# A change to a kernel

A Trainium2 kernel in raw Bass. Each change is traced through the code before it is run; then its result is given, and at the end why.

## The inputs

The reference program's inputs, by name, type and shape:

~~~text
L0_attn_x: float32 [4, 512, 512]
L0_attn_in_proj_w: float32 [2048, 512]
L0_attn_conv_w: float32 [1024, 4]
L0_attn_conv_b: float32 [1024]
L0_attn_x_proj_w: float32 [1296, 1024]
L0_attn_dt_proj_w: float32 [16, 16]
L0_attn_dt_proj_b: float32 [16]
L0_attn_A_log: float32 [16]
L0_attn_D: float32 [16]
L0_attn_out_proj_w: float32 [512, 1024]
L0_ffn_Wr: float32 [16, 512]
L0_ffn_br: float32 [16]
L0_ffn_W1: float32 [2048, 512]
L0_ffn_W2: float32 [512, 2048]
L1_attn_w_qkv: float32 [1536, 512]
L1_attn_w_proj: float32 [512, 512]
L1_attn_b_proj: float32 [512]
L1_ffn_Wg: float32 [8, 512, 512]
L1_ffn_Wu: float32 [8, 512, 512]
L1_ffn_Wd: float32 [8, 512, 512]
L1_ffn_Ga: float32 [2, 512, 64]
L1_ffn_Gb: float32 [2, 64, 512]
L1_ffn_Ua: float32 [2, 512, 64]
L1_ffn_Ub: float32 [2, 64, 512]
L1_ffn_Da: float32 [2, 512, 64]
L1_ffn_Db: float32 [2, 64, 512]
L1_ffn_Wr: float32 [512, 8]
L1_ffn_temperature: float32 [1]
~~~

## The kernel

This version passes the check below. Parts that the changes do not touch are left out, as marked.

~~~python
import math
from contextlib import ExitStack
import concourse.bass as bass
from concourse import mybir
F32 = mybir.dt.float32
F32R = mybir.dt.float32r
ALU = mybir.AluOpType
ACT = mybir.ActivationFunctionType
AX_X = mybir.AxisListType.X
P = 128
NB, SEQ, DM = 4, 512, 512
TOK = NB * SEQ
NCH = TOK // P
CPB = SEQ // P
# ... lines 15 to 19 left out
TAPS = 4
# ... lines 21 to 27 left out
    def sb(self, name, shape, dt=F32):
        return self.ctx.enter_context(self.nc.sbuf_tensor(f"{self.tag}_{name}", shape, dt))
    def ps(self, name, shape):
        return self.ctx.enter_context(self.nc.psum_tensor(f"{self.tag}_{name}", shape, F32))
    def sem(self, name):
        self.sems.append(self.nc.alloc_semaphore(f"{self.tag}_{name}"))
        return self.sems[-1]
# ... lines 35 to 41 left out
        self.eng, self.sem, self.per, self.base, self.k = eng, sem, per, 0, 0
# ... lines 43 to 60 left out
def in_proj(nc, t, ident, pre, x0, wdt, per_head):
    with ExitStack() as ctx:
        k = Kit(nc, ctx, "in")
        MT = 2 * IT
        GRP = 4
# ... lines 66 to 76 left out
        acc = k.ps("acc", [P, 4, 512])
# ... lines 78 to 195 left out
        def _(act):
# ... lines 197 to 206 left out
            def batch(b, first):
                for j in range(IT):
# ... lines 209 to 211 left out
                    nc.scalar.activation(conv[:, j % 2], acc[:, 2 * j % 4], ACT.Identity,
                                         bias=cb[:, j:j + 1], scale=cw[:, j, TAPS - 1:TAPS]).then_inc(s_c, 1)
# ... lines 214 to 221 left out
                    nc.scalar.activation(out_z[:, j % 2], acc[:, 2 * j % 4 + 1], ACT.Silu).then_inc(s_zo, 1)
# ... lines 223 to 283 left out
def inverse_deviation(nc, pool, mv, rstd, const, s_mv, s_eps, s_rstd, n):
    pool.wait_ge(s_mv, n)
    nc.gpsimd.tensor_tensor(rstd, mv[:, 1:2], const[:, 0:1], ALU.add).then_inc(s_eps, 1)
    pool.wait_ge(s_eps, n)
    nc.gpsimd.tensor_tensor(rstd, rstd, const[:, 1:2], ALU.pow).then_inc(s_rstd, 1)
# ... lines 289 to 293 left out
def ssd_phase(nc, t, ident, pre, x0, wdt, per_head):
    with ExitStack() as ctx:
# ... lines 296 to 311 left out
        rr = k.sb("rr", [P, DM])
# ... lines 313 to 333 left out
        rstd, const = k.sb("rstd", [P, 1]), k.sb("const", [P, 2])
# ... lines 335 to 345 left out
        s_const, s_tri = k.sem("constants_ready"), k.sem("triangles_ready")
# ... lines 347 to 384 left out
        def _(sp):
# ... lines 386 to 399 left out
            def step(g, slot, turn, first, left):
# ... lines 401 to 407 left out
                if not first:
                    sp.wait_ge(s_x1, g)
                    sp.dma_start(t["x1"][bass.ds(g * P - P, P), :], rr[:]).then_inc(s_out, 16)
# ... lines 411 to 415 left out
            sp.dma_start(t["x1"][TOK - P:TOK, :], rr[:]).then_inc(s_out, 16)
            sp.wait_ge(s_out, 16 * NCH)
        @block.gpsimd
        def _(pool):
            nc.gpsimd.memset(ones[:], 1.0).then_inc(s_const, 1)
            nc.gpsimd.memset(a_rep[:], 0.0).then_inc(s_const, 1)
            nc.gpsimd.memset(keep[:], 1.0).then_inc(s_const, 1)
            nc.gpsimd.memset(const[:, 0:1], EPS).then_inc(s_const, 1)
            nc.gpsimd.memset(const[:, 1:2], -0.5).then_inc(s_const, 1)
            pool.wait_ge(s_const, 3)
# ... lines 426 to 429 left out
            nc.gpsimd.memset(keep[:, CPB - 1::CPB], 0.0).then_inc(s_const, 1)
            nc.gpsimd.memset(state[:], 0.0).then_inc(s_const, 1)
            pool.wait_ge(s_const, 7)
# ... lines 433 to 469 left out
        def _(act):
# ... lines 471 to 486 left out
            def sums(c, first=False):
# ... lines 488 to 495 left out
                nc.scalar.activation(d_lhs[:], raw(c_two[:]), ACT.Identity, bias=PLUS, scale=MINUS).then_inc(s_dl, 1)
            def clamp(c, first=False):
# ... lines 498 to 502 left out
                nc.scalar.activation(decay[:].rearrange("p h l -> p (h l)"), pd[:].rearrange("p q n -> p (q n)"),
                                     ACT.Relu, scale=-1.0).then_inc(s_rel, 1)
            def decay_exp(c):
                act.wait_ge(s_rel, c + 1)
                nc.scalar.activation(decay[:], decay[:], ACT.Exp, scale=-1.0).then_inc(s_dec, 1)
# ... lines 508 to 552 left out
        def _(pe):
# ... lines 554 to 594 left out
            def step(g, slot, turn, first, left):
                if first:
                    pe.wait_ge(s_const, 7)
# ... lines 598 to 660 left out
            for kt in range(IT):
# ... lines 662 to 668 left out
                if kt == 4:
                    pe.wait_ge(s_tri, 2)
                    pe.wait_ge(s_const, 7)
# ... lines 672 to 675 left out
        def _(dve):
# ... lines 677 to 684 left out
            def masks():
# ... lines 686 to 694 left out
                dve.wait_ge(s_const, 7)
# ... lines 696 to 772 left out
            def residual_sum(g, first=False):
# ... lines 774 to 777 left out
                tt(rr[:], pc[:], res[:], ALU.add).then_inc(s_rr, 1)
# ... lines 779 to 781 left out
            def normalize(g):
                dve.wait_ge(s_rstd, g + 1)
                ts(rr[:], rr[:], mv[:, 0:1], rstd[:], ALU.subtract, ALU.mult).then_inc(s_x1, 1)
# ... lines 785 to 829 left out
def inverse_deviations(nc, pool, mv, rstd, minus_half, s_eps, s_rstd, n):
    nc.gpsimd.tensor_scalar(rstd, mv[:, :, 1], EPS, None, ALU.add).then_inc(s_eps, 1)
    pool.wait_ge(s_eps, n)
    nc.gpsimd.tensor_tensor(rstd, rstd, minus_half, ALU.pow).then_inc(s_rstd, 1)
def ffn_phase(nc, t, ident, acc, gated, w_qkv=None):
    with ExitStack() as ctx:
# ... lines 836 to 838 left out
        NE = 8 if gated else 16
# ... lines 840 to 857 left out
        GRP = CPB
        lg, pr, sel, gold = (k.sb(n, [P, GRP, NE]) for n in ("lg", "pr", "sel", "gold"))
# ... lines 860 to 862 left out
        stats, mv, rstd = k.sb("stats", [P, CPB, 6]), k.sb("mv", [P, CPB, 2]), k.sb("rstd", [P, CPB])
# ... lines 864 to 877 left out
        s_lg, s_lgc = k.sem("logits_summed"), k.sem("logits_copied")
        s_lgT, s_wts = k.sem("logits_turned"), k.sem("logits_on_tokens")
# ... lines 880 to 893 left out
        def _(sp):
# ... lines 895 to 901 left out
            if not gated:
                for c in range(CPB):
                    sp.dma_start(acc[:, c], t["x1"][c * P:(c + 1) * P, :]).then_inc(s_x0[c], 16)
            sp.dma_start(rw_raw[:], t[TAG + "router"]).then_inc(s_small, 16)
# ... lines 906 to 908 left out
            sp.dma_start(up_raw[:], t[TAG + "up"][0]).then_inc(s_lu, 16)
# ... lines 910 to 912 left out
            sp.wait_ge(s_wts, 1)
# ... lines 914 to 933 left out
            if gated:
                for ch in range(NCH):
                    sp.wait_ge(s_norm, ch + 1)
                    sp.dma_start(t["out"][ch // CPB, bass.ts(ch % CPB, P)], acc[:, ch]).then_inc(s_out, 16)
# ... lines 938 to 965 left out
        def _(act):
            def turned_logits(b):
                act.wait_ge(s_lg, b + 1)
# ... lines 969 to 1015 left out
            def router_functions(n, part):
                if not gated and part == 0:
                    act.wait_ge(s_z, n + 1)
                    nc.scalar.activation(pr[:], lg[:], ACT.Exp).then_inc(s_e, 1)
                if gated and part == 0:
                    act.wait_ge(s_z, 2 * n + 1)
                    nc.scalar.activation(pr[:], lg[:], ACT.Sigmoid).then_inc(s_e, 1)
                if gated and part == 1:
                    act.wait_ge(s_z, 2 * n + 2)
                    nc.scalar.activation(sel[:], lg[:], ACT.Exp, scale=-1 / 0.1).then_inc(s_e, 1)
                    nc.scalar.activation(pr[:], lg[:], ACT.Exp, scale=-1 / 0.3).then_inc(s_e, 1)
# ... lines 1027 to 1032 left out
        def _(pe):
            def logits(b):
                pe.wait_ge(s_rwlo, 1)
                pe.wait_ge(s_xlo, b * KT + KT)
                for kt in range(KT):
                    x = bass.ts(b, SEQ)
                    pe.matmul(pu[0:2 * NE, b], rw[:, kt], xc_hi[:, kt, x], start=kt == 0, stop=False)
                    ins = pe.matmul(pu[0:NE, b], rw[:, kt, 0:NE], xc_lo[:, kt, x], start=False, stop=kt == KT - 1)
                ins.then_inc(s_lg, 1)
# ... lines 1042 to 1062 left out
            ins.then_inc(s_wts, 1)
            def merge(e, i, before):
                if i == 0:
                    pe.wait_ge(s_lora, 64 * e + 64)
                    pe.wait_ge(s_lgc, 1)
# ... lines 1068 to 1112 left out
        def _(dve):
# ... lines 1114 to 1141 left out
            dve.wait_ge(s_wts, 1)
            parts = pd[:, 0, 0:NCH * 2 * NE].rearrange("p (c e) -> p c e", c=NCH)
            link(nc.vector.tensor_copy(wts[:], parts[:, :, 0:NE]))
            tt_(wts[:], wts[:], parts[:, :, NE:2 * NE], ALU.add).then_inc(s_lgc, 1)
            dve.wait_ge(s_lgc, 1)
# ... lines 1147 to 1155 left out
            def router_blocks(n, part):
                w = wts[:, n * GRP:(n + 1) * GRP]
                if part == 0:
                    link(tt_(w, w, rb[:].unsqueeze(1).broadcast_to([P, GRP, NE]), ALU.add))
                    link(red(sum1[:], w, AX_X, ALU.max))
                    tt_(lg[:], w, over(sum1[:], NE), ALU.subtract).then_inc(s_z, 1)
# ... lines 1162 to 1172 left out
            def router_golden(n, part):
                w = wts[:, n * GRP:(n + 1) * GRP]
                if part == 0:
                    if n == 0:
                        link(nc.vector.reciprocal(rb[:], rb[:]))
                    ts(lg[:], w, rb[:], None, ALU.mult).then_inc(s_z, 1)
                if part == 1:
# ... lines 1180 to 1185 left out
                    tt_(lg[:], lg[:], cmp1[:, :, 0], ALU.max).then_inc(s_z, 1)
# ... lines 1187 to 1192 left out
                if part == 3:
# ... lines 1194 to 1202 left out
                    link(tt_(gold[:], gold[:], over(sum2[:], NE), ALU.mult))
                    link(tt_(gold[:], gold[:], sel[:], ALU.add))
                    inverse_of_sum(gold[:])
                    for unit_, expert, size in ORDER:
                        link(tt_(w[:, :, unit_:unit_ + size], gold[:, :, expert:expert + size],
                                 over(sum1[:], size), ALU.mult))
# ... lines 1209 to 1212 left out
            def add_down(m, f, tt, u, stats_after=False):
                for c in range(CPB):
# ... lines 1215 to 1220 left out
                    stt(out=acc[:, ch], in0=pd[:, c], scalar=w, in1=acc[:, ch],
                        op0=ALU.mult, op1=ALU.add).then_inc(s_acc, 1)
                    if stats_after:
# ... lines 1224 to 1226 left out
                        nc.vector.bn_stats(stats[:, c], acc[:, ch]).then_inc(s_bn, 1)
            def finish(n, part):
                if part == 0:
# ... lines 1230 to 1232 left out
                    for c in range(CPB):
                        nc.vector.bn_stats(stats[:, c], acc[:, n * CPB + c]).then_inc(s_bn, 1)
# ... lines 1235 to 1240 left out
                if part >= 2:
                    for c in (2 * part - 4, 2 * part - 3):
                        ch = n * CPB + c
                        ts(acc[:, ch], acc[:, ch], mv[:, c, 0:1], rstd[:, c:c + 1], ALU.subtract,
# ... lines 1245 to 1289 left out
    return pe.matmul(out, ll, rh, start=False, stop=True, skip_group_check=True)
class Map:
# ... lines 1292 to 1299 stand in the diff
        k = Kit(nc, ctx, "attn")
        AH, AD = 16, 32
# ... lines 1302 to 1308 left out
        NE, R = 8, 64
        SLOTS = 2 * NE
        PC = 2 * CPB
        GOLD_C, GOLD_LO, GOLD_HI = 0.36787944117144233, 0.5 - 0.28768207245178085, 0.5
        ORDER = ((0, 2, 3), (3, 0, 2), (5, 5, 3))
        LORA = (6, 7, 8, 9)
        MERGING, TURNING, SCORING, RANKING = (5, 6, 7, 8), 10, 11, 12
# ... lines 1316 to 1323 stand in the diff
        wq_hi, wq_lo = (at_a.sb(n, [P, KT, 3 * DM], F32R) for n in ("wq_hi", "wq_lo"))
        wp_hi, wp_lo = (at_a.sb(n, [P, KT, DM], F32R) for n in ("wp_hi", "wp_lo"))
        qT = at_a.sb("qT", [P, CPB, G, P])
        ax_hi, ax_lo = (at_a.sb(n, [P, KT, P], F32R) for n in ("x_hi", "x_lo"))
        aq = at_a.sb("q", [P, DM])
        vo = at_a.sb("vo", [P, G, VW])
        kk = at_a.sb("k", [P, DM])
        o = at_a.sb("o", [P, G, HG, AD])
        o_hi, o_lo = (at_a.sb(n, [P, KT, P], F32R) for n in ("o_hi", "o_lo"))
        bd = at_a.sb("bd", [P, G, OW])
        bias = at_a.sb("bias", [P, DM])
        rr = at_a.sb("rr", [P, DM])
# ... lines 1336 to 1342 stand in the diff
        part_b = lambda m, n, i: m.sb(f"{n}{i}", [P, 2, SEQ], F32R)
        s3 = at_m.sb("s3", [P, 2, 2, P])
        for i in range(7):
            a_hi[i] = part_a(at_m, "a_hi", i)
        for i in range(7):
            b_hi[i], b_lo[i] = part_b(at_m, "b_hi", i), part_b(at_m, "b_lo", i)
        dn_lo = at_m.sb("dn_lo", [P, 2, 2, DM], F32R)
        h_hi, h_lo = (at_m.sb(n, [P, 2, 2 * SEQ], F32R) for n in ("h_hi", "h_lo"))
# ... lines 1351 to 1360 stand in the diff
        xr = at_m.sb("xr", [P, KT, 2 * SEQ])
        up_raw = at_m.sb("up_raw", [P, 2, 2, 2, KT, P])
        for i in range(7):
            a_lo[i] = part_a(at_m, "a_lo", i)
        wts = at_m.sb("wts", [P, NCH, NE])
        rw_raw = at_m.sb("rw_raw", [P, KT, NE])
# ... lines 1367 to 1373 stand in the diff
        scratch = up_raw[:, 1].rearrange("p i m k c -> p (i m k c)")
        first_cmp = [scratch[:, i * DM:(i + 1) * DM].rearrange("p (c i j) -> p c i j", c=PC, i=NE) for i in (0, 1)]
        first_log = [scratch[0:2 * NE, i * DM:(i + 1) * DM] for i in (2, 3)]
# ... lines 1377 to 1382 left out
        pt, pq, pk, pv = (k.ps(n, [P, 512]) for n in ("pt", "pq", "pk", "pv"))
        pvk, po = k.ps("pvk", [P, 2, 512]), k.ps("po", [P, 2, 512])
        X, Y, Z = (lambda i: pvk[:, i]), (lambda i: (pt, pk)[i][:]), (lambda i: po[:, i])
        ring_bank = (pv, pq)
# ... lines 1387 to 1389 left out
        s_const = k.sem("attn_constants_ready")
# ... lines 1391 to 1397 left out
        s_o, s_od = k.sem("out_summed"), k.sem("out_ready")
        s_oT, s_ohi, s_olo = k.sem("out_transposed"), k.sem("out_hi_ready"), k.sem("out_lo_ready")
# ... lines 1400 to 1405 stand in the diff
        s_ld = k.sem("down_loaded")
        s_lora = k.sem("lora_loaded")
        s_mst = k.sem("merged_stored")
        s_mem = k.sem("constants_ready")
        s_et, s_xr = k.sem("x_turned"), k.sem("x_turned_ready")
        s_lg, s_lgc, s_lgt, s_wts = (k.sem(n) for n in ("logits_summed", "logits_copied", "logits_on_tokens",
# ... lines 1412 to 1444 left out
        at = lambda n, *which: isinstance(n, int) and n in which
# ... lines 1446 to 1459 left out
        def _(sp):
            sp.dma_start(bias[:], t["proj_b"]).then_inc(s_bias, 16)
# ... lines 1462 to 1477 left out
            for n in range(2 * SLOTS):
# ... lines 1479 to 1498 left out
                if n == SLOTS + 1:
                    for ch in range(PC):
                        sp.wait_ge(s_norm, ch + 1)
                        sp.dma_start(t["out"][ch // CPB, bass.ts(ch % CPB, P)], acc[:, ch]).then_inc(s_out, 16)
            for ch in range(PC, NCH):
                sp.wait_ge(s_norm, ch + 1)
                sp.dma_start(t["out"][ch // CPB, bass.ts(ch % CPB, P)], acc[:, ch]).then_inc(s_out, 16)
            sp.wait_ge(s_out, 16 * NCH)
        @block.gpsimd
        def _(pool):
            nc.gpsimd.memset(vo[:, :, P:VW], 1.0).then_inc(s_vones, 1)
# ... lines 1510 to 1519 stand in the diff
            nc.gpsimd.memset(lower[:], 1.0).then_inc(s_mem, 1)
            pool.wait_ge(s_mem, 2)
            nc.gpsimd.affine_select(out=lower[:], in_=lower[:], compare_op=ALU.is_ge, fill=0.0, base=-1,
                                    pattern=[[1, NE], [-1, NE]], channel_multiplier=0).then_inc(s_mem, 1)
            def with_bias(n):
                pool.wait_ge(s_xT, n + 1)
# ... lines 1526 to 1531 stand in the diff
                if part == 0:
                    pool.wait_ge(s_lu[par], 16 * turn + 16)
# ... lines 1534 to 1551 left out
            def x_sums(pair, part):
                b11, b12, b21, b22 = (block_b(kh, b) for kh in range(2) for b in range(2))
                if part == 0:
                    if pair == 0:
                        pool.wait_ge(s_xr, PC)
                    pool.wait_ge(s_blo, 7 * pair + 1)
                    tt(b11, b12, b11, ALU.subtract).then_inc(s_bsum, 1)
                if part == 1:
                    pool.wait_ge(s_blo, 7 * pair + 3)
                    tt(b11, b22, b11, ALU.subtract).then_inc(s_bsum, 1)
# ... lines 1562 to 1567 stand in the diff
            def hidden_low(n, tile):
                (m, b), src = tile, {(0, 0): c_t[0][:, 0], (1, 0): c_t[1][:, 0], (1, 1): c_t[2][:, 0],
                                     (0, 1): c_last[:]}[tile]
# ... lines 1571 to 1573 left out
            def deviations(pair):
                pool.wait_ge(s_mv, PC * pair + PC)
                nc.gpsimd.tensor_scalar(rstd[:], mv[:, :, 1], EPS, None, ALU.add).then_inc(s_eps, 1)
                pool.wait_ge(s_eps, pair + 1)
                nc.gpsimd.tensor_tensor(rstd[:, 0:CPB], rstd[:, 0:CPB], minus_half[:], ALU.pow)
                nc.gpsimd.tensor_tensor(rstd[:, CPB:PC], rstd[:, CPB:PC], minus_half[:], ALU.pow).then_inc(s_rstd, 1)
            def slot(n, u, s):
# ... lines 1581 to 1587 left out
                if at(n, SLOTS - 1):
                    x_sums(1, 0)
# ... lines 1590 to 1592 left out
                if at(n, SLOTS - 1):
                    x_sums(1, 1)
# ... lines 1595 to 1600 stand in the diff
                if n >= CPB and n != NCH - 1:
                    deviation(n - CPB)
                if n == 2 * CPB - 1:
                    weight_sums(0, 0, 0, 0)
                if n == 2 * CPB:
                    weight_sums(0, 0, 0, 1)
# ... lines 1607 to 1617 stand in the diff
            hidden_low(LAST, (0, 1))
            deviations(1)
        @block.scalar
        def _(act):
            def cut_x(n):
# ... lines 1623 to 1625 left out
                nc.scalar.activation(ax_hi[:].rearrange("p k n -> p (k n)"), pt[:], ACT.Copy).then_inc(s_xhi, 1)
            def cut_out(m):
# ... lines 1628 to 1633 stand in the diff
                nc.scalar.activation(xr[:, :, bass.ts(ch, P)], pt[:].rearrange("p (k n) -> p k n", k=KT),
                                     ACT.Copy).then_inc(s_xr, 1)
            def logits_copy(b):
                rows = 2 * NE if b == 0 else NE
                act.wait_ge(s_lg, b + 1)
                nc.scalar.activation(first_log[b][0:rows], pt[0:rows], ACT.Copy).then_inc(s_lgc, 1)
            def chunk(n):
# ... lines 1641 to 1643 left out
                    act.wait_ge(s_qT, n)
                nc.scalar.activation(aq[:], pq[:], ACT.Relu).then_inc(s_qr, 1)
# ... lines 1646 to 1653 stand in the diff
                nc.scalar.activation(kk[:], pk[:], ACT.Relu).then_inc(s_kr, 1)
                act.wait_ge(s_qT, n + 1)
                if m >= 0:
                    act.wait_ge(s_o, m + 1)
                nc.scalar.activation(qT[:, n % CPB].rearrange("p g n -> p (g n)"), pq[:], ACT.Copy).then_inc(s_qTc, 1)
                if len(turns) > 1:
# ... lines 1660 to 1665 stand in the diff
                    act.wait_ge(s_w, 16)
                    nc.scalar.activation(wp_hi[:], wp_raw[:], ACT.Copy).then_inc(s_whi, 1)
# ... lines 1668 to 1683 left out
            def x_high(pair, q):
# ... lines 1685 to 1690 left out
                elif q == 0:
                    act.wait_ge(s_xr, CPB)
# ... lines 1693 to 1697 left out
                elif q == 6:
                    act.wait_ge(s_xr, PC)
# ... lines 1700 to 1724 left out
            def router_functions(pair, part):
                if part == 0:
                    act.wait_ge(s_z, 2 * pair + 1)
                    nc.scalar.activation(pr[:], lg[:], ACT.Sigmoid).then_inc(s_e, 1)
                if part == 1:
                    act.wait_ge(s_z, 2 * pair + 2)
                    nc.scalar.activation(sel[:], lg[:], ACT.Exp, scale=-1 / 0.1).then_inc(s_e, 1)
                    nc.scalar.activation(pr[:], lg[:], ACT.Exp, scale=-1 / 0.3).then_inc(s_e, 1)
# ... lines 1733 to 1736 left out
            def slot(n, u, s):
# ... lines 1738 to 1750 left out
                if at(n, SLOTS - 1):
                    x_high(1, 0)
# ... lines 1753 to 1758 stand in the diff
                    following(0, 1, 2, 3)
                if at(n, RANKING):
                    router_functions(1, 0)
# ... lines 1762 to 1775 left out
                if at(n, RANKING):
                    router_functions(1, 1)
# ... lines 1778 to 1790 left out
            for n in range(NCH):
# ... lines 1792 to 1801 left out
                    up_high(0, 0, 0, 2)
                    up_high(0, 0, 0, 3)
# ... lines 1804 to 1822 stand in the diff
        @block.tensor
        def _(pe):
            pe.sem_inc(s_oT, 1)
            pe.sem_inc(s_p, 1)
            def turn_x(n):
                if n:
                    pe.wait_ge(s_xlo, n)
                for kt in range(KT):
                    ins = pe.transpose(pt[:, bass.ts(kt, P)], acc[:, n, bass.ts(kt, P)], ident[:])
                ins.then_inc(s_xT, 1)
            def ahead_x(i):
                ch = sum(AHEAD.values(), ())[i]
                if i:
                    pe.wait_ge(s_xr, i)
                pe.wait_ge(s_ln, ch + 2)
                for kt in range(KT):
                    ins = pe.transpose(pt[:, bass.ts(kt, P)], acc[:, ch, bass.ts(kt, P)], ident[:])
                ins.then_inc(s_et, 1)
            def qkv(i, sem, cut_first):
                if cut_first:
                    pe.wait_ge(s_wlo, i + 2)
                for kt in range(KT):
                    ins = product(pe, (pq, pk, pv)[i][:], (ax_hi[:, kt], ax_lo[:, kt]),
# ... lines 1846 to 1848 left out
            def turn_q(n):
                pe.wait_ge(s_qr, n + 1)
                for g in range(G):
                    ins = pe.transpose(pq[:, bass.ts(g, P)], aq[:, bass.ts(g, P)], ident[:])
# ... lines 1853 to 1860 left out
            def attend(m):
                pe.wait_ge(s_od, m + 1)
                for g in range(G):
                    ins = pe.matmul(po[:, g // 2, (g % 2) * 256:(g % 2) * 256 + OW], qT[:, m % CPB, g], bd[:, g],
                                    start=True, stop=True)
                ins.then_inc(s_o, 1)
# ... lines 1867 to 1877 left out
            class Ring:
                def __init__(self):
                    self.base, self.off = 0, 0
                def enter(self, n):
                    self.base, self.off = ring_of(n), 0
                    self.odd = self.base % 2 if isinstance(self.base, int) else 1
# ... lines 1884 to 1887 left out
            ring = Ring()
            def up(n, q, i):
                bank, first = ((X, True), (Y, True), (X, False), (Z, True), (X, False), (Z, False), (X, False))[q]
                if i == 0:
                    pe.wait_ge(s_alo, 7 * n + q + 1)
                    if q == 1 and at(n, 0):
                        pe.wait_ge(s_lgt, 1)
                    if at(n, 0, SLOTS):
                        pe.wait_ge(s_blo, 7 * (n // SLOTS) + B_TURN[q])
                sem, count = ((s_silu, 4 * n) if i == 0 else (s_h, 4 * n), (s_c11, 2 * n - 1 + i), (s_e1, 2 * n + 1 + i),
                              (s_c21, 2 * n - 1 + i), (s_u2, 2 * n + 1 + i), (s_c22, 2 * n + 1 + i),
                              (s_u4, 2 * n + 1 + i))[q]
                reach(pe, sem, count)
                for kt in range(2):
                    ins = accumulate(pe, bank(i), (a_hi[q][:, i, kt], a_lo[q][:, i, kt]),
                                     (b_hi[q][:, kt], b_lo[q][:, kt]), first and kt == 0)
                ins.then_inc(s_up, 1)
            def down(n, par, c):
# ... lines 1906 to 1912 left out
                bank = ring.bank()
# ... lines 1914 to 1917 left out
            def merge(n, j):
                e, s = (n - LORA[0]) // 2, n % 2
                bank = ring.bank()
# ... lines 1921 to 1933 left out
            def turn(j):
                bank = ring.bank()
                if j == 0:
                    pe.wait_ge(s_ln, NCH + 1)
                for c in range(CPB):
                    ins = pe.transpose(bank[:, bass.ts(c, P)], acc[:, PC + (j // KT) * CPB + c, bass.ts(j % KT, P)], ident[:])
                ins.then_inc(s_ring, 1)
            def logits(bank, b):
                for kt in range(KT):
                    ins = pe.matmul(bank[0:NE], rw_raw[:, kt], xr[:, kt, bass.ts(b, SEQ)], start=kt == 0, stop=kt == KT - 1)
                return ins
# ... lines 1945 to 1950 left out
            def turn_logits(bank, log_t, parts=False):
                for c in range(PC):
                    w = 2 * NE if parts and c < CPB else NE
                    ins = pe.transpose(bank[:, c * 2 * NE:c * 2 * NE + w], log_t[c // CPB][0:w, bass.ts(c % CPB, P)],
                                       ident[0:w, 0:w])
                return ins
            def extras(n, c):
# ... lines 1958 to 1962 left out
                if at(n, SCORING) and c < 2:
                    if c == 0:
                        pe.wait_ge(s_free, ring_of(SCORING))
                    logits(ring.bank(), c).then_inc(s_ring, 1)
                if at(n, SCORING) and c == 2:
                    pe.wait_ge(s_free, ring_of(SCORING) + 3)
                    turn_logits(ring.bank(), log_t).then_inc(s_ring, 1)
            def slot(n, u, s):
                ring.enter(n)
                for q in range(7):
                    for i in range(2):
                        if not (at(n, 0) and (q, i) in FIRST):
                            up(n, q, i)
# ... lines 1976 to 1979 left out
            def chunk(n):
# ... lines 1981 to 1986 left out
                if m >= 0:
                    if c == 0:
                        pe.wait_ge(s_bd, b)
                    attend(m)
                    pe.wait_ge(s_olo, m + 1)
# ... lines 1992 to 2001 stand in the diff
                turn_q(n)
# ... lines 2003 to 2015 stand in the diff
                    pe.wait_ge(s_vr, n)
                qkv(2, s_v, n == 0)
# ... lines 2018 to 2020 left out
                if n < NCH - 1:
                    if turns:
# ... lines 2023 to 2028 stand in the diff
                if n == 0:
                    pe.wait_ge(s_vones, 1)
                add_vk(n, c)
                if m >= 0:
                    if n == CPB:
                        pe.wait_ge(s_wlo, 5)
                    project(m, pv)
            turn_x(0)
            for n in range(NCH):
# ... lines 2038 to 2053 stand in the diff
            ring.enter(LAST + 1)
            for c in range(PC):
                down(LAST, LAST % 2, c)
        @block.vector
        def _(dve):
            division = Chain(dve, c_div, 2)
            flat = lambda ap: ap.rearrange("p k n -> p (k n)")
            for sem in (s_od, s_olo, s_pa, s_ln):
                dve.sem_inc(sem, 1)
            def low_x(n):
                dve.wait_ge(s_xhi, n + 1)
                tt_(flat(ax_lo[:]), pt[:], raw(flat(ax_hi[:])), ALU.subtract).then_inc(s_xlo, 1)
            def norm_in(m, bank):
                dve.wait_ge(s_p, m + 1 + 1)
                dve.wait_ge(s_ln, m + 1)
                dve.wait_ge(s_xb, m + 1)
                tt_(rr[:], bank[:], acc[:, m], ALU.add).then_inc(s_pa, 1)
                dve.wait_ge(s_pa, m + 1 + 1)
                layer_norm_stats(nc, dve, rr[:], astats[:], amv[:], s_abn, s_amv, m + 1, s_bias)
            def norm_out(m):
                dve.wait_ge(s_arstd, m + 1)
                ts(acc[:, m], rr[:], amv[:, 0:1], arstd[:], ALU.subtract, ALU.mult).then_inc(s_ln, 1)
            def divide(m):
                division.round(m)
                dve.wait_ge(s_o, m + 1)
                outs = po[:].rearrange("p t (g n) -> p (t g) n", g=2)
                division.link(ts(den[:], outs[:, :, P:OW], AEPS, None, ALU.add))
                division.link(nc.vector.reciprocal(den[:], den[:]))
                dve.wait_ge(s_oT, m + 1)
                for g in range(G):
                    ins = tt_(o[:, g], outs[:, g, 0:P].rearrange("p (h d) -> p h d", h=HG),
                              den[:, g].unsqueeze(2).broadcast_to([P, HG, AD]), ALU.mult)
                ins.then_inc(s_od, 1)
            def low_out(m):
                dve.wait_ge(s_ohi, m + 1)
# ... lines 2089 to 2095 stand in the diff
                for i in range(2):
                    two = pvk[:, i].rearrange("p (g n) -> p g n", g=2)
# ... lines 2098 to 2102 left out
            def chunk(n):
                m = n - CPB
                if m >= 0:
                    divide(m)
                if n == TOKENS_AT:
# ... lines 2108 to 2113 stand in the diff
                nc.vector.tensor_copy(vo[:, :, 0:P], pv[:].rearrange("p (g n) -> p g n", g=G)).then_inc(s_vr, 1)
                if m >= 0:
                    low_out(m)
# ... lines 2117 to 2123 left out
                if m >= 0 and n < NCH - 1:
                    norm_in(m, pv)
                    norm_out(m)
# ... lines 2127 to 2130 left out
            over = lambda ap, n: ap.unsqueeze(2).broadcast_to([P, ap.shape[1], n])
# ... lines 2132 to 2136 left out
            def x_low(pair, q):
                src = {0: block_b(0, 0), 1: block_b(1, 0), 4: block_b(0, 0), 2: block_b(0, 0), 3: block_b(0, 1),
                       5: block_b(1, 0), 6: block_b(1, 1)}[q]
                dve.wait_ge(s_bhi, 7 * pair + B_TURN[q])
                tt_(b_lo[q][:], src, raw(b_hi[q][:]), ALU.subtract).then_inc(s_blo, 1)
# ... lines 2142 to 2144 left out
            class Ring:
                def __init__(self):
                    self.base, self.off = 0, 0
                def enter(self, n):
                    self.base, self.off = ring_of(n), 0
                    self.odd = self.base % 2 if isinstance(self.base, int) else 1
# ... lines 2151 to 2154 left out
            ring = Ring()
            def add_down(c, pair, w):
                bank = ring.bank()
                ch = PC * pair + c
                reach(dve, s_free, ring.base + ring.off - 8)
                stt(out=acc[:, ch], in0=bank, scalar=wts[:, ch, w] if isinstance(w, slice) else wts[:, ch, bass.ds(w, 1)],
                    in1=acc[:, ch], op0=ALU.mult, op1=ALU.add).then_inc(s_free, 1)
            def merge(n, j):
                bank = ring.bank()
# ... lines 2164 to 2174 left out
            def extras(n, c):
# ... lines 2176 to 2178 left out
                if at(n, TURNING):
                    bank = ring.bank()
                    nc.vector.tensor_copy(xr[:, c % KT, bass.ts(c // KT, SEQ)], bank).then_inc(s_free, 1)
                if at(n, SCORING) and c < 2:
                    bank = ring.bank()
                    dve.wait_ge(s_hlo, 4 * n)
                    nc.vector.tensor_copy(log_t[c][0:NE], bank[0:NE]).then_inc(s_free, 1)
                if at(n, SCORING) and c == 2:
                    bank = ring.bank()
                    nc.vector.tensor_copy(wts[:, PC:NCH], on_tokens(bank)[:, :, 0:NE]).then_inc(s_free, 1)
                    dve.wait_ge(s_free, ring.base + ring.off)
            on_tokens = lambda bank: bank[:, 0:PC * 2 * NE].rearrange("p (c e) -> p c e", c=PC)
# ... lines 2191 to 2198 left out
            def ranks(p, cmp1, cmp2):
                pj = p.unsqueeze(2).broadcast_to([P, PC, NE, NE])
                pi = p.unsqueeze(3).broadcast_to([P, PC, NE, NE])
# ... lines 2202 to 2209 left out
            def router(pair, part):
                cmp1, cmp2 = first_cmp if pair == 0 else (cmp_1, cmp_2)
                w = wts[:, pair * PC:(pair + 1) * PC]
                if part == 0:
                    if pair == 0:
                        dve.wait_ge(s_small, 32)
                        dve.wait_ge(s_mem, 3)
                        link(nc.vector.reciprocal(rb[:], rb[:]))
                    ts(lg[:], w, rb[:], None, ALU.mult).then_inc(s_z, 1)
                if part == 1:
                    dve.wait_ge(s_e, 3 * pair + 1)
                    link(ts(gold[:], pr[:], GOLD_LO, None, ALU.is_ge))
                    link(ts(flag[:], pr[:], GOLD_HI, None, ALU.is_le))
                    link(tt_(gold[:], gold[:], flag[:], ALU.mult))
                    link(ts(lg[:], pr[:], GOLD_C, None, ALU.subtract))
                    link(ts(flag[:], lg[:], -1.0, None, ALU.mult))
                    tt_(lg[:], lg[:], flag[:], ALU.max).then_inc(s_z, 1)
                if part == 2:
                    dve.wait_ge(s_e, 3 * pair + 2)
                    link(tt_(gold[:], gold[:], sel[:], ALU.mult))
                    dve.wait_ge(s_e, 3 * pair + 3)
                    ranks(pr[:], cmp1, cmp2)
                if part == 3:
                    link(red(sel[:], cmp1[:], AX_X, ALU.add))
                    ts(sel[:], sel[:], 1.5, None, ALU.is_lt).then_inc(s_router, 1)
                    dve.wait_ge(s_router, pair + 1)
                    link(tt_(sel[:], sel[:], pr[:], ALU.mult))
                    inverse_of_sum(sel[:])
                    link(tt_(sel[:], sel[:], over(sum1[:], NE), ALU.mult))
                    link(red(sum1[:], gold[:], AX_X, ALU.add))
                    link(ts(sum2[:], sum1[:], 1e-8, None, ALU.is_lt))
                    link(tt_(sel[:], sel[:], over(sum2[:], NE), ALU.mult))
                    link(ts(sum2[:], sum2[:], -1.0, 1.0, ALU.mult, ALU.add))
                    link(tt_(gold[:], gold[:], over(sum2[:], NE), ALU.mult))
                    link(tt_(gold[:], gold[:], sel[:], ALU.add))
                    inverse_of_sum(gold[:])
                    for unit_, expert, size in ORDER:
                        link(tt_(w[:, :, unit_:unit_ + size], gold[:, :, expert:expert + size],
                                 over(sum1[:], size), ALU.mult))
            def finish(pair, part):
                if part == 0 and not pair:
                    dve.wait_ge(s_free, ring_of(SLOTS + 1))
                if part in (0, 1):
                    for c in range(CPB * part, CPB * part + CPB):
                        if pair:
                            reach(dve, s_free, ring.base + c + 1)
                        nc.vector.bn_stats(stats[:, c], acc[:, PC * pair + c]).then_inc(s_bn, 1)
                if part == 2:
                    for c in range(PC):
                        dve.wait_ge(s_bn, PC * pair + c + 1)
# ... lines 2260 to 2267 left out
            def side_work(n, c):
                if at(n, RANKING):
                    if c in (0, 4, 6, 7):
                        router(1, {0: 0, 4: 1, 6: 2, 7: 3}[c])
# ... lines 2272 to 2277 left out
            def slot(n, u, s):
                more = not at(n, LAST)
                merging = at(n, *MERGING)
                ring.enter(n)
# ... lines 2282 to 2291 left out
                if at(n, SLOTS):
                    x_low(1, 5)
                    x_low(1, 6)
# ... lines 2295 to 2297 left out
                if at(n, SLOTS - 1):
                    x_low(1, 0)
# ... lines 2300 to 2303 left out
                if at(n, SLOTS - 1):
                    x_low(1, 1)
# ... lines 2306 to 2315 left out
                if at(n, SLOTS - 1):
                    x_low(1, 4)
# ... lines 2318 to 2327 left out
                if at(n, SLOTS - 1):
                    x_low(1, 2)
# ... lines 2330 to 2334 left out
                if at(n, SLOTS - 1):
                    x_low(1, 3)
# ... lines 2337 to 2346 left out
            for n in range(NCH):
# ... lines 2348 to 2353 left out
                if n == 9:
                    x_low(0, 0)
                    x_low(0, 1)
                if n == 10:
                    up_low(0, 0, 2)
                    up_low(0, 0, 3)
# ... lines 2360 to 2388 stand in the diff
                for s in range(2):
                    slot(2 * u + s, u, s)
            for n in range(2 * SLOTS - 2, 2 * SLOTS):
                slot(n, n // 2, n % 2)
            ring.enter(LAST + 1)
            for c in range(PC):
# ... lines 2395 to 2401 left out
def build(nc, t):
    with nc.sbuf_tensor("ident", [P, P], F32) as ident:
        with nc.sbuf_tensor("pre", [P, TOK * DM // P], F32) as pre, nc.sbuf_tensor("x0", [P, 2, IT, P], F32R) as x0, \
                nc.sbuf_tensor("wdt", [NH, DI + NH], F32) as wdt, nc.sbuf_tensor("heads", [P, 3, NH], F32) as per_head:
            in_proj(nc, t, ident, pre, x0, wdt, per_head)
            ssd_phase(nc, t, ident, pre, x0, wdt, per_head)
        with nc.sbuf_tensor("acc", [P, NCH, DM], F32) as acc:
            with nc.sbuf_tensor("w_qkv", [P, KT, 3 * DM], F32) as w_qkv:
                ffn_phase(nc, t, ident, acc, gated=False, w_qkv=w_qkv)
                attn_experts(nc, t, ident, acc, w_qkv)
def lay_out(inp):
    import numpy as np
    def cm(w):
        return w.T.reshape(w.shape[1] // P, P, w.shape[0]).transpose(1, 0, 2)
    def rows(v):
        return np.broadcast_to(v, (P, v.shape[0]))
    def up_tiles(w):
        u, n = w.shape[:2]
        return w.reshape(u, n, KT, P, 4, P).transpose(0, 3, 1, 4, 2, 5)
    def down_tiles(w):
        return w.reshape(w.shape[0], 4, P, DM).transpose(0, 2, 1, 3)
# ... lines 2423 to 2457 left out
def kernel(**inputs):
# ... lines 2459 to 2462 left out
    t = {n: nc.dram_tensor(f"in_{n}", v.shape, F32, kind="ExternalInput").ap() for n, v in laid.items()}
    for n, shape in (("xh", (IT, P, TOK)), ("xl", (IT, P, TOK)), ("zs", (IT, P, TOK)), ("x1", (TOK, DM)),
                     ("e_up_m", (4, P, 2, 2, KT, P)), ("e_dn_m", (4, P, 2, DM))):
        t[n] = nc.dram_tensor(n, shape, F32, kind="Internal").ap()
# ... lines 2467 to 2470 left out
~~~

## The check

Each version is built for the chip and then run in the instruction-level simulator with its race detector on. The run must end, and the outputs must be finite and agree with the reference within bounds. A version can fail by a data race, a semaphore race, a deadlock, NaN or inf, wrong values, a read of memory that it has not written, or a refusal by the build. The simulator fills memory that was never written with NaN and refuses most reads of bytes that still belong to an earlier tile.

## Change 1, to the kernel above

~~~diff
--- before.py
+++ after.py
@@ -1292,8 +1292,10 @@
     def __init__(self, nc, tag, pos):
         self.nc, self.tag, self.pos = nc, tag, pos
     def sb(self, name, shape, dt=F32):
-        offset = self.pos
-        self.pos += (4 * math.prod(shape[1:]) + 31) // 32 * 32
+        size = 4 * math.prod(shape[1:])
+        line = 128 if size >= 2048 else 32
+        offset = (self.pos + line - 1) // line * line
+        self.pos = offset + size
         return self.nc.alloc_sbuf_tensor_at(f"{self.tag}_{name}", shape, dt, offset=offset)
 def attn_experts(nc, t, ident, acc, w_qkv):
     with ExitStack() as ctx:
@@ -1316,8 +1318,9 @@
         B_TURN = {0: 1, 1: 2, 4: 3, 2: 4, 3: 5, 5: 6, 6: 7}
         H_TURN = {(0, 0): 1, (1, 0): 2, (1, 1): 3, (0, 1): 4}
         FIRST = ((0, 0), (0, 1), (1, 0))
+        TAIL = NCH - CPB
         AHEAD = {8: (0, 1), 9: (2, 3), 10: (4, 5), 11: (6,), 12: (7,)}
-        PARTS_AT, PLAIN_AT, TOKENS_AT = 12, 13, 13
+        PARTS_AT, PLAIN_AT, TOKENS_AT = 11, 12, 13
         w_pos = nc.sbuf_base - 4 * KT * 3 * DM
         at_a = Map(nc, "attn", nc.sbuf_base)
         wp_raw = at_a.sb("wp_raw", [P, KT, DM])
@@ -1336,7 +1339,7 @@
         same = at_a.sb("same", [P, HG, AD])
         den = at_a.sb("den", [P, G, HG])
         astats, amv = at_a.sb("stats", [P, 6]), at_a.sb("mv", [P, 2])
-        arstd, const = at_a.sb("rstd", [P, 1]), at_a.sb("const", [P, 2])
+        arstd, shift, const = at_a.sb("rstd", [P, 1]), at_a.sb("shift", [P, 1]), at_a.sb("const", [P, 3])
         at_m = Map(nc, "moe", w_pos)
         a_hi, a_lo, b_hi, b_lo = [None] * 7, [None] * 7, [None] * 7, [None] * 7
         part_a = lambda m, n, i: m.sb(f"{n}{i}", [P, 2, 2, P], F32R)
@@ -1351,10 +1354,10 @@
         dn_hi = at_m.sb("dn_hi", [P, 2, 2, DM], F32R)
         dn_raw = at_m.sb("dn_raw", [P, 2, DM])
         c_t = [at_m.sb("c_t0", [P, 2, SEQ])]
-        at_m.pos += 32
+        at_m.pos += 128
         c_t += [at_m.sb(f"c_t{i}", [P, 2, SEQ]) for i in (1, 2)]
         c_last = at_m.sb("c_last", [P, SEQ])
-        at_m.pos += 64
+        at_m.pos += 128
         cmp_1, cmp_2 = (at_m.sb(n, [P, PC, NE, NE]) for n in ("cmp1", "cmp2"))
         stats, mv, rstd = at_m.sb("stats", [P, PC, 6]), at_m.sb("mv", [P, PC, 2]), at_m.sb("rstd", [P, PC])
         at_m = Map(nc, "moe", at_a.pos)
@@ -1367,7 +1370,8 @@
         rw = at_m.sb("rw", [P, KT, 2 * NE], F32R)
         rb = at_m.sb("rb", [P, 1])
         lower = at_m.sb("lower", [P, NE, NE])
-        lg, pr, sel, gold, flag = (at_m.sb(n, [P, PC, NE]) for n in ("lg", "pr", "sel", "gold", "flag"))
+        lg, pr, sel, gold = (at_m.sb(n, [P, PC, NE]) for n in ("lg", "pr", "sel", "gold"))
+        flag = sel
         sum1, sum2 = at_m.sb("sum1", [P, PC]), at_m.sb("sum2", [P, PC])
         minus_half = at_m.sb("minus_half", [P, CPB])
         assert at_m.pos <= nc.sbuf_top, at_m.pos - nc.sbuf_top
@@ -1400,6 +1404,7 @@
         s_p, s_pa = k.sem("projected"), k.sem("residual_added")
         s_abn, s_amv, s_aeps, s_arstd, s_ln = (k.sem(n) for n in ("attn_bn_stats_ready", "attn_mv_ready", "attn_eps_added",
                                                                  "attn_rstd_ready", "attn_normalized"))
+        s_shift = k.sem("attn_shift_ready")
         c_div = k.sem("dve_division_steps")
         s_small = k.sem("router_loaded")
         s_lu = [k.sem(f"up_loaded{i}") for i in range(2)]
@@ -1510,10 +1515,11 @@
             nc.gpsimd.memset(const[:, 0:1], EPS).then_inc(s_const, 1)
             nc.gpsimd.memset(const[:, 1:2], -0.5).then_inc(s_const, 1)
             nc.gpsimd.memset(same[:], 1.0).then_inc(s_const, 1)
-            pool.wait_ge(s_const, 3)
+            nc.gpsimd.memset(const[:, 2:3], -1.0).then_inc(s_const, 1)
+            pool.wait_ge(s_const, 4)
             nc.gpsimd.affine_select(out=same[:], in_=same[:], compare_op=ALU.is_ge, fill=0.0, base=0,
                                     pattern=[[-AD, HG], [0, AD]], channel_multiplier=1).then_inc(s_const, 1)
-            pool.wait_ge(s_const, 4)
+            pool.wait_ge(s_const, 5)
             nc.gpsimd.affine_select(out=same[:], in_=same[:], compare_op=ALU.is_ge, fill=0.0, base=AD - 1,
                                     pattern=[[AD, HG], [0, AD]], channel_multiplier=-1).then_inc(s_const, 1)
             nc.gpsimd.memset(minus_half[:], -0.5).then_inc(s_mem, 1)
@@ -1526,6 +1532,11 @@
                 nc.gpsimd.tensor_tensor(acc[:, n], acc[:, n], bias[:], ALU.add).then_inc(s_xb, 1)
             def deviation(m):
                 inverse_deviation(nc, pool, amv[:], arstd[:], const[:], s_amv, s_aeps, s_arstd, m + 1)
+                if m >= TAIL - 1:
+                    nc.gpsimd.tensor_tensor(shift[:], amv[:, 0:1], const[:, 2:3], ALU.mult).then_inc(s_shift, 1)
+                    pool.wait_ge(s_shift, 2 * (m - TAIL + 1) + 1)
+                    pool.wait_ge(s_arstd, m + 1)
+                    nc.gpsimd.tensor_tensor(shift[:], shift[:], arstd[:], ALU.mult).then_inc(s_shift, 1)
             tt = nc.gpsimd.tensor_tensor
             def weight_sums(n, par, turn, part):
                 a11, a12, a21, a22 = (block_a(par, m, kh) for m in range(2) for kh in range(2))
@@ -1562,6 +1573,7 @@
                 if part == 2:
                     pool.wait_ge(s_lg, 2)
                     tt(b12, b22, b12, ALU.subtract).then_inc(s_bsum, 1)
+                if part == 3:
                     pool.wait_ge(s_blo, 7 * pair + 2)
                     pool.wait_ge(s_bsum, 4 * pair + 2)
                     tt(b21, b21, b11, ALU.subtract).then_inc(s_bsum, 1)
@@ -1595,6 +1607,7 @@
                 hidden_low(n, (1, 0))
                 if at(n, SLOTS - 1):
                     x_sums(1, 2)
+                    x_sums(1, 3)
             pool.wait_ge(s_bias, 16)
             for n in range(NCH):
                 with_bias(n)
@@ -1607,11 +1620,12 @@
                     weight_sums(0, 0, 0, 2)
                 if n == PLAIN_AT:
                     x_sums(0, 0)
-            deviation(NCH - CPB - 1)
             x_sums(0, 1)
-            deviation(NCH - CPB)
+            deviation(TAIL - 1)
             x_sums(0, 2)
-            for m in range(NCH - CPB + 1, NCH):
+            deviation(TAIL)
+            x_sums(0, 3)
+            for m in range(TAIL + 1, NCH):
                 deviation(m)
             slots(pool, slot)
             hidden_low(LAST, (1, 1))
@@ -1628,6 +1642,9 @@
                 act.wait_ge(s_oT, m + 1 + 1)
                 act.wait_ge(s_p, m + 1)
                 nc.scalar.activation(o_hi[:].rearrange("p k n -> p (k n)"), pk[:], ACT.Copy).then_inc(s_ohi, 1)
+            def norm_out(m):
+                act.wait_ge(s_shift, 2 * (m - TAIL + 1) + 2)
+                nc.scalar.activation(acc[:, m], rr[:], ACT.Identity, bias=shift[:], scale=arstd[:]).then_inc(s_ln, 1)
             def ahead_x(i):
                 ch = sum(AHEAD.values(), ())[i]
                 act.wait_ge(s_et, i + 1)
@@ -1646,8 +1663,6 @@
                 turns = AHEAD.get(n, ())
                 if turns:
                     ahead_x(turns[0])
-                if n == PLAIN_AT:
-                    logits_copy(1)
                 act.wait_ge(s_k, n + 1)
                 if n:
                     act.wait_ge(s_vk, n)
@@ -1660,6 +1675,12 @@
                     ahead_x(turns[1])
                 if n == PARTS_AT:
                     logits_copy(0)
+                if n == PLAIN_AT:
+                    logits_copy(1)
+                if n == TOKENS_AT:
+                    router_functions(0, 0)
+                if n == TOKENS_AT + 1:
+                    router_functions(0, 1)
                 if m >= 0:
                     cut_out(m)
                 if n == 0:
@@ -1753,6 +1774,8 @@
                 silu(n, s_c11, 0)
                 take(n, 0, 2, s_u2, 1, 2)
                 take(n, 1, 2, s_u2, 1, 2)
+                if at(n, 0):
+                    norm_out(NCH - 1)
                 if at(n, SLOTS - 1):
                     x_high(1, 1)
                 if plain:
@@ -1804,19 +1827,19 @@
                 if n == 11:
                     up_high(0, 0, 0, 4)
                     up_high(0, 0, 0, 5)
-                if n == 13:
-                    router_functions(0, 0)
-                if n == 14:
-                    router_functions(0, 1)
-            cut_out(NCH - 4)
             x_high(0, 4)
-            cut_out(NCH - 3)
+            cut_out(TAIL)
+            cut_out(TAIL + 1)
+            norm_out(TAIL - 1)
             x_high(0, 2)
-            cut_out(NCH - 2)
+            cut_out(TAIL + 2)
+            norm_out(TAIL)
             x_high(0, 3)
-            cut_out(NCH - 1)
+            cut_out(TAIL + 3)
+            norm_out(TAIL + 1)
             x_high(0, 5)
             x_high(0, 6)
+            norm_out(TAIL + 2)
             slots(act, slot)
             hidden_high(LAST, (1, 1), used_by(LAST, 7))
             hidden_high(LAST, (0, 1), used_by(LAST, 7))
@@ -1992,10 +2015,9 @@
                 turns = AHEAD.get(n, ())
                 if turns:
                     ahead_x(turns[0])
-                if n == PLAIN_AT:
-                    pe.wait_ge(s_lgc, 1)
-                    pe.wait_ge(s_xr, PC)
-                    logits(pt[:], 1).then_inc(s_lg, 1)
+                if n == TOKENS_AT:
+                    pe.wait_ge(s_lgc, 2)
+                    turn_logits(pt[:], first_log, True).then_inc(s_wts, 1)
                 if n:
                     pe.wait_ge(s_kr, n)
                 qkv(1, s_k, n == 0)
@@ -2003,13 +2025,13 @@
                 if len(turns) > 1:
                     ahead_x(turns[1])
                 if n == PARTS_AT:
-                    pe.wait_ge(s_xr, PC)
+                    pe.wait_ge(s_xr, turns[-1])
                     pe.wait_ge(s_rwlo, 1)
                     pe.wait_ge(s_blo, 2)
                     logits_of_parts(pt[:]).then_inc(s_lg, 1)
-                if n == TOKENS_AT:
-                    pe.wait_ge(s_lgc, 2)
-                    turn_logits(pt[:], first_log, True).then_inc(s_wts, 1)
+                if n == PLAIN_AT:
+                    pe.wait_ge(s_xr, PC)
+                    logits(pt[:], 1).then_inc(s_lg, 1)
                 if m >= 0:
                     pe.wait_ge(s_pa, m + 1)
                 if n:
@@ -2023,6 +2045,8 @@
                         pe.wait_ge(s_xr, turns[-1] + 1)
                     if n == PARTS_AT:
                         pe.wait_ge(s_lgc, 1)
+                    if n == PLAIN_AT:
+                        pe.wait_ge(s_lgc, 2)
                     if n == TOKENS_AT:
                         pe.wait_ge(s_lgt, 1)
                     turn_x(n + 1)
@@ -2038,16 +2062,16 @@
                 chunk(n)
             pe.wait_ge(s_bd, NB)
             pe.wait_ge(s_qTc, NCH)
-            attend(NCH - CPB)
+            ring.enter(0)
+            attend(TAIL)
             for c in range(CPB):
-                m = NCH - CPB + c
+                m = TAIL + c
+                if c < len(FIRST):
+                    up(0, *FIRST[c])
                 pe.wait_ge(s_olo, m + 1)
                 turn_out(m)
                 if c < CPB - 1:
                     attend(m + 1)
-                if c:
-                    ring.enter(0)
-                    up(0, *FIRST[c - 1])
                 pe.wait_ge(s_pa, m if c else m + 1)
                 project(m, (pv, pq)[c % 2])
             slots(pe, slot)
@@ -2089,7 +2113,7 @@
                 tt_(flat(o_lo[:]), pk[:], raw(flat(o_hi[:])), ALU.subtract).then_inc(s_olo, 1)
             def mask_vk(b):
                 if b == 0:
-                    dve.wait_ge(s_const, 5)
+                    dve.wait_ge(s_const, 6)
                 dve.wait_ge(s_vk, CPB * b + CPB)
                 if b:
                     dve.wait_ge(s_o, CPB * b)
@@ -2108,6 +2132,10 @@
                     dve.wait_ge(s_wts, 1)
                     link(nc.vector.tensor_copy(wts[:, 0:PC], on_tokens(pt[:])[:, :, 0:NE]))
                     tt_(wts[:, 0:CPB], wts[:, 0:CPB], on_tokens(pt[:])[:, 0:CPB, NE:2 * NE], ALU.add).then_inc(s_lgt, 1)
+                    dve.wait_ge(s_lgt, 1)
+                    router(0, 0)
+                if n == TOKENS_AT + 2:
+                    router(0, 3)
                 dve.wait_ge(s_v, n + 1)
                 if n:
                     dve.wait_ge(s_vk, n)
@@ -2360,29 +2388,28 @@
                 if n == 11:
                     up_low(0, 0, 4)
                     up_low(0, 0, 5)
-                if n == 13:
-                    dve.wait_ge(s_lgt, 1)
-                    router(0, 0)
-                if n == 14:
+                if n == TOKENS_AT:
                     router(0, 1)
-                if n == 15:
+                if n == TOKENS_AT + 1:
                     router(0, 2)
-            for c in range(CPB):
-                m = NCH - CPB + c
-                divide(m)
-                if c:
-                    norm_out(m - 2)
-                low_out(m)
-                norm_in(m - 1, (pv, pq)[(c - 1) % 2] if c else pv)
-                if c == 0:
-                    router(0, 3)
-                if c < 3:
-                    x_low(0, (4, 2, 3)[c])
-            norm_out(NCH - 2)
+            divide(TAIL)
+            x_low(0, 4)
+            low_out(TAIL)
+            divide(TAIL + 1)
+            norm_in(TAIL - 1, pv)
+            low_out(TAIL + 1)
+            divide(TAIL + 2)
+            norm_in(TAIL, pv)
+            x_low(0, 2)
+            low_out(TAIL + 2)
+            divide(TAIL + 3)
+            norm_in(TAIL + 1, pq)
+            x_low(0, 3)
+            low_out(TAIL + 3)
+            norm_in(TAIL + 2, pv)
             x_low(0, 5)
-            norm_in(NCH - 1, (pv, pq)[(CPB - 1) % 2])
             x_low(0, 6)
-            norm_out(NCH - 1)
+            norm_in(TAIL + 3, pq)
             for n in range(SLOTS + 2):
                 slot(n, n // 2, n % 2)
             with dve.Fori(NE + 1, 2 * NE - 1) as u:
~~~

### Trace

**Step 1. The hunks in order.**
- `Map.sb` puts buffers of 2048 bytes or more on 128-byte lines, and `at_m.pos += 32/64` becomes `+= 128` twice.
- `TAIL = 12` is new. `PARTS_AT, PLAIN_AT, TOKENS_AT` go from 12, 13, 13 to 11, 12, 13.
- `shift` is new, `const` grows to three columns, `flag = sel`, and `s_shift` is new.
- Pool has one more memset, the `s_const` waits go up by one, `deviation` builds `shift`, `x_sums` gets a part 3, and the tail calls are reordered.
- ACT gets `norm_out`, and `logits_copy(0/1)` and `router_functions` move.
- PE moves the three logits steps on bank `pt`, changes their `s_xr`/`s_lgc` waits, and moves the first `up` calls.
- DVE moves `router` and rebuilds the tail.

**Step 2. Do the overlaid buffers still line up?** Offsets are taken from `sbuf_base`, which is congruent with `w_pos` modulo 128 because they differ by 24576.
- Attention side: `aq` is at 86016 and `vo` at 88064. The old 32-byte gap implies a `vo` of 2064 bytes, so `kk` lands at 90240, `o` at 92288, `o_hi` at 94336 and `bd` at 98432. If `bd` is 2112 bytes, `bias` is at 100608 and `rr` at 102656.
- Expert side: `c_t0` ends at 90112, plus 128 gives `c_t1` at 90240. `c_last` is 98432..100480, plus 128 gives `cmp_1` at 100608 and `cmp_2` at 102656.

`cmp_2` lies exactly on `rr`, and only pair 1 uses it, long after `norm_out(15)`. The small `stats`, `mv`, `rstd` stay inside `same`.

**Step 3. Space.** `const` ends at 105420, so `xr` starts at 105472. `xr`, `up_raw` and `a_lo` add 47104, giving 152576, and the small buffers end at 154864. The old end was 105248 + 47104 + 2560 = 154912. The new end is 48 bytes lower if the base is on a 128-byte line, and at most 48 bytes higher if not. `ident`, `acc` and `w_qkv` add 57856, for 212720 against about 208 KiB = 212992 usable. It fits by that count, although unseen constants below the base leave a small doubt.

**Step 4. Does `flag = sel` lose data?** Router part 1 reads `flag` last in `tt_(lg[:], lg[:], flag[:], ALU.max).then_inc(s_z, 1)`. ACT writes `sel` only after `act.wait_ge(s_z, 2 * pair + 2)`. Pair 1 reuses it after pair 0's part 3 on the same engine, through linked steps. It holds.

**Step 5. `norm_out` on ACT.** For m = 11, Pool writes `shift` (`s_shift` 1), waits for 1 and for `s_arstd` 12, and writes again (2). ACT waits for 2·0+2 = 2. For m = 15 it waits for 10, and Pool has made 10 increments.

Can Pool overwrite `shift` while ACT reads it? `deviation(m+1)` first waits on `s_amv`, which follows `norm_in(m+1)`, which waits `s_ln` m+2, given by `norm_out(m)`. The same chain protects `rr`, `amv` and `arstd`. `s_ln` gets 1 + 11 increments from DVE and then five from ACT, ordered by that chain. The last makes 17, which `turn` awaits as `NCH + 1`.

**Step 6. `s_const`.** Four memsets give 4, the first select 5 and the second 6. The waits are 4, 5 and, in `mask_vk`, 6, so they agree. `const[:, 2:3]` is written before the wait for 4.

**Step 7. Bank `pt` in chunk 11.** Here n = 11, `turns = AHEAD[11] = (6,)`, and n equals `PARTS_AT`. PE issues, in order:
- `ahead_x(6)`: `pe.wait_ge(s_xr, 6)`, then `s_ln` 8, then four transposes into `pt`, and `s_et` becomes 7.
- `pe.wait_ge(s_kr, 11)`, `qkv(1, ...)`, and `turn_q(11)`, which waits `s_qr` 12.
- No second `ahead_x`, since `len(turns)` is 1.
- `pe.wait_ge(s_xr, turns[-1])`, `pe.wait_ge(s_rwlo, 1)`, `pe.wait_ge(s_blo, 2)`, then `logits_of_parts(pt[:])`.

On ACT, `ahead_x(6)` waits `s_et` 7, reads all of `pt` into `xr`, and increments `s_xr` to 7.

Is that read finished before the matmuls write `pt`? The wait value is `turns[-1]` = 6. Six increments are the copies of indices 0 to 5, and PE already waited for 6 before its own transposes. The wait is met at once and says nothing of copy 6.

**Step 8. Can another wait cover copy 6?**
- `s_qr` 12 comes from the Relu into `aq`, which ACT issues before `ahead_x(turns[0])`, so it cannot imply the copy.
- `s_kr` 11 is the Relu into `kk` of chunk 10; chunk 11's own Relu follows the copy and makes 12.
- `s_blo` 2 comes from `x_low(0, 0)` and `x_low(0, 1)` at DVE's n == 9.
- `s_rwlo` is incremented in lines not printed, but it counts the router weight's low part, which has no printed tie to this copy.
- The later `pe.wait_ge(s_xr, turns[-1] + 1)` = 7 stands after the logits, before `turn_x(12)`.

The body of `logits_of_parts` is left out. Its caller puts the waits outside it, and no printed line inside `qkv` or `turn_q` adds one.

So ACT's read of `pt` and PE's write of `pt` in chunk 11 are unordered. The Trainium skill's page on PSUM says that a TensorE write and a ScalarE read on the same bank and quadrant at once raise a collision and give wrong data. Moving `PARTS_AT` from 12, where the wait was `PC` = 8 = 7 + 1, lost the one.

**Step 9. The other moved logits.** In chunk 12, `turns = (7,)`, and `pe.wait_ge(s_xr, PC)` = 8 does cover copy 7. `logits(pt[:], 1)` follows `turn_x(12)`'s wait `s_lgc` 1, and `s_lgc` 2 guards `turn_x(13)`. In chunk 13, `turn_logits` waits `s_lgc` 2 and writes `pt` after the cut whose `s_xlo` `turn_x` and `qkv` depend on; `turn_x(14)` waits `s_lgt` 1. These are in order.

**Step 10. Does the tail stall?** `attend(12)` leads to `divide(12)`. `turn_out(12)` leads to `cut_out(12)` and `low_out(12)`. `attend(13)` leads to `divide(13)`, then `norm_in(11)`, and then `project(12)`, which waits `s_pa` 13. `cut_out(13)` precedes `norm_out(11)` on ACT, and `norm_in(12)` on DVE follows `low_out(13)`. No cycle appears.

**Step 11. Weighing.** One fault stands: in chunk 11 PE may start the logits in `pt` while ACT still copies the seventh turned chunk out of it. It follows from a wait value that is already met on every schedule, and a race detector should report it before anything numerical is compared. The forecast is a data race on PSUM; the remaining doubt is the unseen body of `logits_of_parts` and the tight space.

Verdict before the run: it fails with a data race (chance of passing: 5 in 100).

### Result

The version failed with a data race.

~~~text
PsumBankConflict: PSUM bank conflict (core 0): Activation READ(attn_pt) and the earlier PE WRITE(attn_pt) both use PSUM bank 0, partitions 0-31, and nothing orders them: the earlier instruction is PE instruction #5381 and engine Activation is only synchronized with PE instructions through #5362.
Prior Instruction I-11156 :  PE Matmult out=[dt.float32@attn_pt_set:[[512, 16], [1, 512]]] in=[dt.float32r@moe_b_hi0_7565_set+512:[[1024, 128], [1, 512]], dt.float32r@moe_rw_7604_set+16:[[64, 128], [1, 16]]] start_tensor_calc=False stop_tensor_calc=False tile_size=(128, 32) tile_position=(0, 0) 
Current Instruction I-8654 : ACT Activation wait:S[attn_x_turned]>=7 out=[dt.float32@moe_xr_7593_set+768:[[4096, 128], [1024, 4], [1, 128]]] in=[dt.float32@attn_pt_set:[[512, 128], [1, 512]], 0, 1, 0] func=ActivationFunctionType.Copy  update:S[attn_x_turned_ready]++1
~~~

## Trying a fix

Steps 7 and 8 found this fault. The message's ACT copy waits `attn_x_turned` >= 7, so it is copy 6 of chunk 11, and the PE Matmult into `attn_pt`, #5381, belongs to `logits_of_parts`. The wait for `turns[-1]`, 6, omits that copy; the repair must count its increment, the seventh.

~~~diff
--- before.py
+++ after.py
@@ -2026,5 +2026,5 @@
                     ahead_x(turns[1])
                 if n == PARTS_AT:
-                    pe.wait_ge(s_xr, turns[-1])
+                    pe.wait_ge(s_xr, turns[-1] + 1)
                     pe.wait_ge(s_rwlo, 1)
                     pe.wait_ge(s_blo, 2)
~~~

With 7 awaited, the matmuls into `pt` follow ACT's seventh copy. ACT reaches that copy before its `s_k` wait and needs only `s_et` 7, which PE has already given, so no cycle arises. No count or space changes. The remaining risk is a second fault hidden behind the first: the moved router steps, the rebuilt tail, or the shared `flag` and `sel`, parts of which rest on lines left out. Chance of passing: 85 in 100.

The patched version passed the check.

The pass confirms that the wait value was the fault, and that no second fault hid behind it in the simulator; the patched version was not run on a chip. The patch cures: 7 counts the increment of ACT's own read of `pt`. It gives up only the forbidden overlap of that read with the logits, and keeps the whole change. No other printed place needs the same mend, since chunk 12 waits for `PC`.

## Why change 1 failed

The deciding rule is in the code: with a zero-based index, copy i makes `s_xr` equal i + 1, so a wait for i leaves copy i out. The Trainium skill's PSUM page adds that a TensorE write and a ScalarE read on one bank and quadrant at once collide and spoil data. A chip would be exposed too (not run). Before the change this step stood at 12 behind `pe.wait_ge(s_xr, PC)`, and `PC` is 8 = 7 + 1.

The trace in hindsight. Steps 7 and 8 decided it, and they hold: the wait is already met, and no other printed wait covers the copy.

Step 8 rested on the left-out body of `logits_of_parts` and unseen `s_rwlo` lines; the failing run settles that neither orders the copy. Step 3 left space in doubt, with unseen sizes; the version was built and reached the simulator, so it fits. Steps 5, 9 and 10 (the `shift` chain, the other `pt` uses, the tail) are borne out in the simulator by the pass of the patched version, which differs in one wait. Step 2 left `bd` open, but printed shapes give its 2112 bytes: `G` and `HG` are 4, since 512 columns split into `G` groups of `P` and `HG` heads of `AD` = 32 fill `P`, and `den` takes columns `P:OW`, so `OW` is 132. Step 2 is wrong that the old 32-byte gap implies a `vo` of 2064 bytes: it gives only the size rounded up to 2080, and 2064 and 2080 both fit. Either puts `kk` at 90240, so the offsets stand.

To carry over. When a step that overwrites a buffer or bank is moved, or its wait value changes, recount whether some wait before it includes the increment of the last read there. With a count that starts at zero and one increment per copy, copy i of a zero-based list is complete only at i + 1.
